# Key-part stacking with fewer DMAs, a re-ordered key layout, and moved waits around the projection PSUM banks

A Trainium2 kernel in raw Bass, reviewed for correctness before it was run.

## The reference

~~~python
import numpy as np
import jax
import jax.numpy as jnp
def _softmax(x, axis=-1):
    return jax.nn.softmax(x, axis=axis)
def _gelu(x):
    return jax.nn.gelu(x, approximate=True)
def _silu(x):
    return jax.nn.silu(x)
def _sigmoid(x):
    return jax.nn.sigmoid(x)
def _layernorm(x, axis=-1, eps=1e-05):
    m = jnp.mean(x, axis=axis, keepdims=True)
    v = jnp.var(x, axis=axis, keepdims=True)
    return (x - m) / jnp.sqrt(v + eps)
def _scatter_add(tgt, idx, src, axis=0):
    return tgt.at[idx].add(src)
def _segment_sum(src, seg, n):
    return jax.ops.segment_sum(src, seg, n)
kernel_name = 'mk_seq_postln_d1_jaxref_r4_6c9aba'
def setup_inputs(seed: int=0):
    np.random.seed(seed)
    _w = jnp.asarray
    def _L0_attn_setup():
        import jax, jax.numpy as jnp
        import numpy as np
        D_MODEL = 256
        N_HEADS = 16
        N_GROUPS = 4
        CONTEXT_LEN = 128
        D_H = D_MODEL // N_HEADS
        GROUP_SIZE = N_HEADS // N_GROUPS
        B, S = (4, 512)
        key = jax.random.key(seed)
        ks = jax.random.split(key, 9)
        s = 0.02
        return {'x': jax.random.normal(ks[0], (B, S, D_MODEL), dtype=jnp.float32), 'Wq': jax.random.normal(ks[1], (D_MODEL, D_MODEL), dtype=jnp.float32) * s, 'bq': jax.random.normal(ks[2], (D_MODEL,), dtype=jnp.float32) * s, 'Wk': jax.random.normal(ks[3], (D_MODEL, N_GROUPS * D_H), dtype=jnp.float32) * s, 'bk': jax.random.normal(ks[4], (N_GROUPS * D_H,), dtype=jnp.float32) * s, 'Wv': jax.random.normal(ks[5], (D_MODEL, N_GROUPS * D_H), dtype=jnp.float32) * s, 'bv': jax.random.normal(ks[6], (N_GROUPS * D_H,), dtype=jnp.float32) * s, 'Wo': jax.random.normal(ks[7], (D_MODEL, D_MODEL), dtype=jnp.float32) * s, 'bo': jax.random.normal(ks[8], (D_MODEL,), dtype=jnp.float32) * s}
    _L0_attn_in = _L0_attn_setup()
    def _L0_ffn_setup():
        import jax, jax.numpy as jnp
        import numpy as np
        DIM = 256
        def _reference_tuple_inner(x, W_r, W_k, W_v, mu_r, mu_k):
            B, T, C = x.shape
            x_prev = jnp.concatenate([jnp.zeros((B, 1, C), x.dtype), x[:, :-1, :]], axis=1)
            xr = mu_r * x + (1.0 - mu_r) * x_prev
            xk = mu_k * x + (1.0 - mu_k) * x_prev
            r = jax.nn.sigmoid(jnp.einsum('btc,dc->btd', xr, W_r))
            k = jnp.einsum('btc,dc->btd', xk, W_k)
            k_act = jnp.square(jax.nn.relu(k))
            out = r * jnp.einsum('btc,dc->btd', k_act, W_v)
            new_state = x[:, -1, :]
            return (out, new_state)
        key = jax.random.key(seed)
        ks = jax.random.split(key, 6)
        B, T, C = (8, 512, DIM)
        x = jax.random.normal(ks[0], (B, T, C), dtype=jnp.float32)
        s = 1.0 / np.sqrt(C)
        W_r = jax.random.uniform(ks[1], (C, C), jnp.float32, -s, s)
        W_k = jax.random.uniform(ks[2], (C, C), jnp.float32, -s, s)
        W_v = jax.random.uniform(ks[3], (C, C), jnp.float32, -s, s)
        mu_r = jax.random.uniform(ks[4], (C,), jnp.float32)
        mu_k = jax.random.uniform(ks[5], (C,), jnp.float32)
        return {'x': x, 'W_r': W_r, 'W_k': W_k, 'W_v': W_v, 'mu_r': mu_r, 'mu_k': mu_k}
    _L0_ffn_in = _L0_ffn_setup()
    _d = {'L0_attn_x': _L0_attn_in['x'], 'L0_attn_Wq': _L0_attn_in['Wq'], 'L0_attn_bq': _L0_attn_in['bq'], 'L0_attn_Wk': _L0_attn_in['Wk'], 'L0_attn_bk': _L0_attn_in['bk'], 'L0_attn_Wv': _L0_attn_in['Wv'], 'L0_attn_bv': _L0_attn_in['bv'], 'L0_attn_Wo': _L0_attn_in['Wo'], 'L0_attn_bo': _L0_attn_in['bo'], 'L0_ffn_W_r': _L0_ffn_in['W_r'], 'L0_ffn_W_k': _L0_ffn_in['W_k'], 'L0_ffn_W_v': _L0_ffn_in['W_v'], 'L0_ffn_mu_r': _L0_ffn_in['mu_r'], 'L0_ffn_mu_k': _L0_ffn_in['mu_k']}
    _x0 = _d['L0_attn_x']
    _d['L0_attn_x'] = jax.random.normal(jax.random.fold_in(jax.random.key(seed), 1), (1, 4096, 256), dtype=_x0.dtype)
    del _x0
    return _d
def reference(L0_attn_x, L0_attn_Wq, L0_attn_bq, L0_attn_Wk, L0_attn_bk, L0_attn_Wv, L0_attn_bv, L0_attn_Wo, L0_attn_bo, L0_ffn_W_r, L0_ffn_W_k, L0_ffn_W_v, L0_ffn_mu_r, L0_ffn_mu_k):
    def _L0_attn_ref(x, Wq, bq, Wk, bk, Wv, bv, Wo, bo):
        import jax, jax.numpy as jnp
        import numpy as np
        D_MODEL = 256
        N_HEADS = 16
        N_GROUPS = 4
        CONTEXT_LEN = 128
        D_H = D_MODEL // N_HEADS
        GROUP_SIZE = N_HEADS // N_GROUPS
        B, S = (4, 512)
        b, s = (x.shape[0], x.shape[1])
        q = (x @ Wq + bq).reshape(b, s, N_GROUPS, GROUP_SIZE, D_H)
        q = jnp.transpose(q, (0, 2, 3, 1, 4))
        k = jnp.transpose((x @ Wk + bk).reshape(b, s, N_GROUPS, D_H), (0, 2, 1, 3))
        v = jnp.transpose((x @ Wv + bv).reshape(b, s, N_GROUPS, D_H), (0, 2, 1, 3))
        scores = jnp.einsum('bghqd,bgkd->bghqk', q, k) / jnp.sqrt(jnp.float32(D_H))
        i = jnp.arange(s)
        j = jnp.arange(s)
        upper = (i - CONTEXT_LEN)[:, None] >= j[None, :]
        lower = i[:, None] < j[None, :]
        mask = upper | lower
        scores = jnp.where(mask, jnp.float32(-1000000000.0), scores)
        att = jax.nn.softmax(scores, axis=-1)
        out = jnp.einsum('bghqk,bgkd->bghqd', att, v)
        out = jnp.transpose(out, (0, 3, 1, 2, 4)).reshape(b, s, D_MODEL)
        return out @ Wo + bo
    def _L0_ffn_ref(x, W_r, W_k, W_v, mu_r, mu_k):
        import jax, jax.numpy as jnp
        import numpy as np
        DIM = 256
        def _reference_tuple_inner(x, W_r, W_k, W_v, mu_r, mu_k):
            B, T, C = x.shape
            x_prev = jnp.concatenate([jnp.zeros((B, 1, C), x.dtype), x[:, :-1, :]], axis=1)
            xr = mu_r * x + (1.0 - mu_r) * x_prev
            xk = mu_k * x + (1.0 - mu_k) * x_prev
            r = jax.nn.sigmoid(jnp.einsum('btc,dc->btd', xr, W_r))
            k = jnp.einsum('btc,dc->btd', xk, W_k)
            k_act = jnp.square(jax.nn.relu(k))
            out = r * jnp.einsum('btc,dc->btd', k_act, W_v)
            new_state = x[:, -1, :]
            return (out, new_state)
        return _reference_tuple_inner(x, W_r, W_k, W_v, mu_r, mu_k)[0]
    x = L0_attn_x
    x = _layernorm(x + _L0_attn_ref(x, L0_attn_Wq, L0_attn_bq, L0_attn_Wk, L0_attn_bk, L0_attn_Wv, L0_attn_bv, L0_attn_Wo, L0_attn_bo), axis=-1)
    x = _layernorm(x + _L0_ffn_ref(x, L0_ffn_W_r, L0_ffn_W_k, L0_ffn_W_v, L0_ffn_mu_r, L0_ffn_mu_k), axis=-1)
    return x
_drawn_inputs = setup_inputs
def setup_inputs(seed=0):
    import zlib
    import numpy as np
    out = dict(_drawn_inputs(seed))
    spreads = {}
    factors = {'L0_attn_Wq': 8.0,
     'L0_attn_bq': 8.0,
     'L0_attn_Wk': 8.0,
     'L0_attn_bk': 8.0,
     'L0_attn_Wv': 5.693,
     'L0_attn_bv': 8.0,
     'L0_attn_Wo': 4.586,
     'L0_attn_bo': 2.925,
     'L0_ffn_W_r': 3.18,
     'L0_ffn_mu_r': 6.398}
    for name, (base, spread) in spreads.items():
        noise = np.random.default_rng([zlib.crc32(name.encode()), seed]).standard_normal(out[name].shape)
        drawn = base * np.exp(spread * noise) if base else spread * noise
        out[name] = jnp.asarray(drawn.astype(out[name].dtype))
    for name, factor in factors.items():
        out[name] = (out[name] * factor).astype(out[name].dtype)
    return out
~~~

## The kernel before

This version passed the check below.

Parts that the change does not touch are left out, as marked.

~~~python
from contextlib import ExitStack
import concourse.bass as bass
from concourse import mybir
F32 = mybir.dt.float32
BF16 = mybir.dt.bfloat16
ALU = mybir.AluOpType
ACT = mybir.ActivationFunctionType
AX_X = mybir.AxisListType.X
P = 128
HEADS = 16
GROUPS = 4
HPG = HEADS // GROUPS
WINDOW = 128
BLK = 128
SUB = 32
NSUB = BLK // SUB
TILE_KEYS = WINDOW + SUB
SB_BLKS = 4
SB = SB_BLKS * BLK
NTILE = GROUPS * NSUB
TPB = 3
NMAXB = -(-NTILE // TPB)
NSCORE = 2 * GROUPS
PARTS = 3
MPARTS = 2
Q_PART = (0, 1, 2, 0, 1, 0)
K_PART = (0, 0, 0, 1, 1, 2)
Q_RUNS = (3, 2, 1)
NREP = len(Q_PART)
VCOL = 32
MASKED = -1e30
RING = 4
EPS = 1e-5
def attention_channel_mix(nc, x_nat, x_feat, w_first, w_rest, out):
    S, D = out.shape[1], out.shape[2]
    DH = D // HEADS
    DKV = GROUPS * DH
    DC = D // P
    NBLK = S // BLK
    NSB = S // SB
    QCH = D // P
    NCH = QCH + 1
    ROWS = NREP * DH
    SCALE = float(DH) ** -0.5
    assert 2 * DKV == P and ROWS == 96 and NBLK % SB_BLKS == 0 and NSB % 2 == 0
    N_COLS = NCH + 2 * DC
    MU_COL = NCH
    assert QCH * 2 == HPG and GROUPS * SUB == BLK
    out_blk = out.rearrange("b (t p) d -> (b t) p d", p=BLK)
    q_dram = nc.dram_tensor("q_parts", [2, SB_BLKS, QCH, PARTS, P, BLK], BF16, kind="Internal").ap()
    k_dram = nc.dram_tensor("k_parts", [PARTS, DKV, S], BF16, kind="Internal").ap()
    SPILLS = 16
    Q_STACKS = 16 * len(Q_RUNS)
    STACKS = 16 * NREP + Q_STACKS
    MAX_IN = 16 * MPARTS
    with ExitStack() as ctx:
        def sb(name, shape, dt=F32):
            return ctx.enter_context(nc.sbuf_tensor(name, shape, dt))
        def bank(name, dt=F32):
            return ctx.enter_context(nc.psum_tensor(name, [P, 512], dt))
        def sem(name):
            return ctx.enter_context(nc.semaphore(name))
        ident = sb("ident", [P, P])
        ident_b = sb("ident_b", [P, P], BF16)
        edge_f = sb("edge_f", [P, 2, SUB])
        edge_mask = sb("edge_mask", [P, 2, SUB], BF16)
        first_f = sb("first_f", [P, NSUB, TILE_KEYS])
        first_mask = sb("first_mask", [P, NSUB, TILE_KEYS], BF16)
        first = sb("first", [P, N_COLS + DC * NCH * P])
        small_cols = first[:, 0:N_COLS]
        wqkv = first[:, N_COLS:].rearrange("p (c n) -> p c n", c=DC)
        rest_w = sb("rest_w", [P, D + DC * D + 3 * DC * D])
        bo_b = rest_w[:, 0:D]
        wo = rest_w[:, D:D + DC * D].rearrange("p (c n) -> p c n", c=DC)
        w_t = rest_w[:, D + DC * D:].rearrange("p (w c n) -> p w c n", w=3, c=DC)
        minus_half = sb("minus_half", [P, 2])
        edge_k = sb("edge_k", [P, GROUPS, 2 * RING * NSUB, SUB], BF16)
        warm = sb("warm", [P, 1])
        idle_rows = sb("idle_rows", [P, 512], BF16)
        x_in = sb("x_in", [P, 2, SB_BLKS, D])
        x_bo = sb("x_bo", [P, 4, D])
        x_t = sb("x_t", [P, 2, DC, SB])
        kv_proj = sb("kv_proj", [P, SB])
        rest = sb("rest", [P, NCH, SB])
        parts_k = sb("parts_k", [P, PARTS, SB], BF16)
        parts_q = sb("parts_q", [P, SB_BLKS, QCH, PARTS, BLK], BF16)
        qs = sb("qs", [P, 2, SB_BLKS, HPG, GROUPS, BLK], BF16)
        ks = sb("ks", [P, 2, GROUPS, WINDOW + SB], BF16)
        vals = sb("vals", [P, 2, SB_BLKS, GROUPS, VCOL])
        q_tiles = sb("q_tiles", [P, 2, NTILE, HPG * SUB], BF16)
        neg_max = sb("neg_max", [P, NTILE])
        max_parts = sb("max_parts", [P, NTILE, MPARTS], BF16)
        max_rows = sb("max_rows", [P, 2, SUB], BF16)
        probs = sb("probs", [P, 2, NSCORE, HPG * BLK])
        att_q = sb("att_q", [P, HPG * NSUB, VCOL])
        recip = sb("recip", [P, HPG * NSUB])
        att = sb("att", [P, NSUB, HPG, DH])
        att_c = sb("att_c", [P, DC, BLK])
        y1 = sb("y1", [P, D])
# ... lines 100 to 106 left out
        x2 = sb("x2", [P, 3, D])
        x2_t = sb("x2_t", [P, DC, 1 + SB])
        diff = sb("diff", [P, DC, BLK])
        mix = sb("mix", [P, 2, DC, BLK])
# ... lines 111 to 135 left out
        s_proj = sem("s_proj")
        s_pcp = sem("s_pcp")
        s_vtr = sem("s_vtr")
        s_val = sem("s_val")
# ... lines 140 to 145 left out
        s_stack = sem("s_stack")
        s_stack0 = sem("s_stack0")
        s_stack_head = sem("s_stack_head")
        s_stack_rest = sem("s_stack_rest")
        s_spill_k0 = sem("s_spill_k0")
        s_spill_q0 = sem("s_spill_q0")
        s_xt_head = sem("s_xt_head")
        s_tiles = sem("s_tiles")
        s_maxsc = sem("s_maxsc")
        s_max = sem("s_max")
        s_mx = sem("s_mx")
        s_maxrow = sem("s_maxrow")
        s_maxin = [sem("s_maxin0"), sem("s_maxin1")]
        s_score = sem("s_score")
        s_exp = sem("s_exp")
        s_prob = sem("s_prob")
        s_av = sem("s_av")
        s_att_q = sem("s_att_q")
        s_recip = sem("s_recip")
        s_att = sem("s_att")
        s_att_c = sem("s_att_c")
        s_wo_ps = sem("s_wo_ps")
        s_y1 = sem("s_y1")
        s_y2 = sem("s_y2")
        s_ln = [sem("s_ln1"), sem("s_ln2")]
        s_rstd = [sem("s_rstd1"), sem("s_rstd2")]
        s_shift = [sem("s_shift1"), sem("s_shift2")]
        s_x2 = sem("s_x2")
        s_x2tr = sem("s_x2tr")
        s_x2t = sem("s_x2t")
        s_x2p = sem("s_x2p")
        s_diff = sem("s_diff")
        s_mix = sem("s_mix")
        s_r = sem("s_r")
        s_k = sem("s_k")
        s_tanh = sem("s_tanh")
        s_relu = sem("s_relu")
        s_act_k = sem("s_act_k")
        s_v = sem("s_v")
        s_gated = sem("s_gated")
        s_out = sem("s_out")
        s_store = [sem("s_store0"), sem("s_store1")]
        def on(u):
            return 0 <= u < NBLK
        def ahead(u, first=2):
            return u % SB_BLKS == 0 and first <= u // SB_BLKS < NSB
        def of_piece(p):
            return (0, 0, BLK) if p == 0 else (0, BLK, SB) if p == 1 else (p - 1, 0, SB)
        def part(p, m, a):
            s, c0, c1 = of_piece(p)
            if m == 0:
                return by_block(parts_k[:, a, c0:c1])
            return parts_q[:, c0 // BLK:c1 // BLK, m - 1, a]
        def by_block(ap):
            return ap.rearrange("p (j t) -> p j t", t=BLK)
        def loaded(s):
            return (s // 2 + 1) * 16
        def feat_here(p):
            return (s_xt_head, 16) if p == 0 else (s_xt[(p - 1) % 2], loaded(p - 1))
        def spilled_k(p):
            return (s_spill_k0, 16) if p == 0 else (s_spill_k, p * 16)
        def spilled_q(p):
            return (s_spill_q0, SPILLS) if p == 0 else (s_spill_q, p * SPILLS)
        def stacked(t):
            j, s = t % SB_BLKS, t // SB_BLKS
            if s == 0:
                return (s_stack_rest if j else s_stack_head, STACKS)
            return (s_stack, s * Q_STACKS) if j else (s_stack0, s * STACKS)
        def scored(t, i):
            if t == 0:
                return i // 2 + 1
            return t * NSCORE - NSCORE // 2 + i + 1
        def half_of(t):
            return range(NSCORE) if t else range(1, NSCORE, 2)
        def max_bank(t, i):
            if t % SB_BLKS in (1, 2, 3) and t:
                return (max_ps[0], max_ps[1], proj_ps)[i % 3]
            return max_ps[i % 2]
        block = ctx.enter_context(nc.Block())
        @block.sync
        def _(sp):
            def load_feat(p):
                s, c0, c1 = of_piece(p)
                if s >= 2:
                    sp.wait_ge(s_proj, (p - 1) * NCH)
                    sp.nop(nofuse=True)
                sp.dma_start(x_t[:, s % 2, :, c0:c1], x_feat[s][:, :, c0:c1]).then_inc(feat_here(p)[0], 16)
            def load_nat(s):
                if s >= 2:
                    sp.wait_ge(s_xbo, (s - 1) * SB_BLKS)
                    sp.nop(nofuse=True)
                sp.dma_start(x_in[:, s % 2], x_nat[s]).then_inc(s_x[s % 2], 16)
            def spill_q(p):
                s, c0, c1 = of_piece(p)
                sp.wait_ge(s_lo, p * NCH + NCH)
                sp.nop(nofuse=True)
                sp.dma_start(q_dram[s % 2, c0 // BLK:c1 // BLK].rearrange("j m a p t -> p (j m a) t"),
                             parts_q[:, c0 // BLK:c1 // BLK].rearrange("p j m a t -> p (j m a) t")
                             ).then_inc(spilled_q(p)[0], 16)
            def spill_k(p):
                s, c0, c1 = of_piece(p)
                sp.wait_ge(s_lo, p * NCH + 1)
                sp.nop(nofuse=True)
                sp.dma_start(k_dram[:, :, bass.ds(s * SB + c0, c1 - c0)].rearrange("a p t -> p a t"),
                             parts_k[0:DKV, :, c0:c1]).then_inc(spilled_k(p)[0], 16)
            def stack_k(p):
                s, c0, c1 = of_piece(p)
                sp.wait_ge(*spilled_k(p))
                if s >= 2:
                    sp.wait_ge(s_score, scored((s - 1) * SB_BLKS - 1, NSCORE - 1))
                sp.nop(nofuse=True)
                for rep in range(NREP):
                    src = k_dram[K_PART[rep]].rearrange("(g d) t -> d g t", d=DH)
                    rows = slice(rep * DH, (rep + 1) * DH)
                    if s == 0:
                        sp.dma_start(ks[rows, 0, :, WINDOW + c0:WINDOW + c1],
                                     src[:, :, c0:c1]).then_inc(s_stack_rest if p else s_stack_head, 16)
                    else:
                        sp.dma_start(ks[rows, s % 2],
                                     src[:, :, bass.ds(s * SB - WINDOW, WINDOW + SB)]).then_inc(s_stack0, 16)
            def stack_q(p, lo, hi):
                s = of_piece(p)[0]
                sp.wait_ge(*spilled_q(p))
                if s >= 2:
                    sp.wait_ge(s_score, scored((s - 1) * SB_BLKS - 1, NSCORE - 1))
                row = 0
                for run in Q_RUNS:
                    sp.dma_start(qs[row:row + run * DH, s % 2, lo:hi].rearrange("r j (m x) g t -> r (j m) (x g t)", m=QCH),
                                 q_dram[s % 2, lo:hi, :, 0:run].rearrange("j m a (d y) t -> (a d) (j m) (y t)", d=DH)
                                 ).then_inc(stacked(s * SB_BLKS + lo)[0], 16)
                    row += run * DH
            def max_in(t):
                sp.wait_ge(s_maxrow, t + 1)
                sp.nop(nofuse=True)
                for a in range(MPARTS):
                    sp.dma_start(qs[ROWS + a:ROWS + a + 1, t // SB_BLKS % 2, t % SB_BLKS].rearrange("a h g t -> a (h g t)"),
                                 max_rows[a::MPARTS, t % 2]).then_inc(s_maxin[t % 2], 16)
            def store(t):
                sp.wait_ge(s_out, t + 1)
                sp.nop(nofuse=True)
                sp.dma_start(out_blk[t], out_t[:, t % 2]).then_inc(s_store[t % 2], 16)
            load_feat(0)
            load_feat(1)
            load_nat(0)
            load_feat(2)
            spill_k(0)
            spill_q(0)
            spill_k(1)
            stack_k(0)
            spill_q(1)
            stack_k(1)
            stack_q(1, 1, SB_BLKS)
            spill_k(2)
            max_in(0)
            load_nat(1)
            sp.dma_start(rest_w[:, :], w_rest).then_inc(s_restw, 16)
            max_in(1)
            load_feat(3)
            spill_q(2)
            max_in(2)
            stack_k(2)
            stack_q(2, 0, 1)
            max_in(3)
            stack_q(2, 1, SB_BLKS)
            load_feat(4)
# ... lines 311 to 342 left out
            for buf in range(2):
                sp.wait_ge(s_store[buf], 16 * (NBLK // 2) + 1)
                sp.nop(nofuse=True)
        @block.gpsimd
        def _(pool):
# ... lines 348 to 355 left out
            def low_part(p, m):
                s, c0, c1 = of_piece(p)
                pool.wait_ge(s_mid, p * NCH + m + 1)
                nc.gpsimd.tensor_tensor(part(p, m, 2), by_block(rest[:, m, c0:c1]), part(p, m, 1),
                                        ALU.subtract).then_inc(s_lo, 1)
            def mask(t, i):
                if t == 0 and i % 2 == 0:
                    return
                pool.wait_ge(s_exp, scored(t, i))
                pool.nop(nofuse=True)
                v = probs[:, t % 2, i].rearrange("p (h q) -> p h q", q=BLK)
                sign = 1 if i % 2 else -1
                nc.gpsimd.affine_select(out=v, in_=v, compare_op=ALU.is_ge if i % 2 else ALU.is_gt, fill=0.0,
                                        base=0, pattern=[[0, HPG], [sign, BLK]],
                                        channel_multiplier=-sign).then_inc(s_prob, 1)
# ... lines 371 to 386 left out
            def constants():
# ... lines 388 to 394 left out
                nc.gpsimd.affine_select(out=first_f[:, :, :], in_=first_f[:, :, :], compare_op=ALU.is_ge, fill=MASKED,
                                        base=-WINDOW, pattern=[[SUB, NSUB], [1, TILE_KEYS]],
                                        channel_multiplier=0).then_inc(s_const, 1)
                pool.wait_ge(s_ident, 1)
                for h in range(HPG):
                    q = slice(h * SUB, (h + 1) * SUB)
                    pool.wait_ge(s_const, 5 + h)
                    nc.gpsimd.affine_select(out=first_f[q, :, WINDOW:], in_=first_f[q, :, WINDOW:],
                                            compare_op=ALU.is_ge, fill=MASKED, base=0, pattern=[[0, NSUB], [-1, SUB]],
                                            channel_multiplier=1).then_inc(s_const, 1)
# ... lines 405 to 537 left out
        def _(act):
            def high_part(p, m):
                s, c0, c1 = of_piece(p)
                ps = head_banks[p][m] if p < 2 else proj_ps
                act.wait_ge(s_proj, p * NCH + m + 1)
                if s:
                    if m:
                        act.wait_ge(s_spill_q, (p - 1) * SPILLS)
                    else:
                        act.wait_ge(s_spill_k, (p - 1) * 16)
                    if p == 2:
                        act.wait_ge(*(spilled_q(0) if m else spilled_k(0)))
                nc.scalar.activation(part(p, m, 0), by_block(ps[:, 0:c1 - c0]), ACT.Identity,
                                     bias=small_cols[:, m:m + 1]).then_inc(s_hi, 1)
                if m == 0:
                    if s:
                        act.wait_ge(s_vtr, p)
                    nc.scalar.activation(kv_proj[:, c0:c1], ps[:, 0:c1 - c0], ACT.Identity,
                                         bias=small_cols[:, 0:1]).then_inc(s_pcp, 1)
            def middle_part(p, m):
                s, c0, c1 = of_piece(p)
                act.wait_ge(s_rest, p * NCH + m + 1)
                nc.scalar.copy(part(p, m, 1), by_block(rest[:, m, c0:c1])).then_inc(s_mid, 1)
            def edge_keys(t):
                j, s = t % SB_BLKS, t // SB_BLKS
                act.wait_ge(*stacked(t if s == 0 else s * SB_BLKS))
                if t >= RING:
                    act.wait_ge(s_maxsc, (t - RING + 2) * NMAXB)
                slot = edge_k[0:ROWS].rearrange("r g (e n b) k -> r g e n (b k)", e=2, b=NSUB)
                keys = ks[0:ROWS, s % 2, :, WINDOW + j * BLK:WINDOW + (j + 1) * BLK]
                nc.scalar.copy(slot[:, :, :, t % RING], keys.unsqueeze(2).to_broadcast([ROWS, GROUPS, 2, BLK])
                               ).then_inc(s_edge, 1)
            def exps(t, i):
                if t == 0 and i % 2 == 0:
                    return
                act.wait_ge(s_score, scored(t, i))
                if i <= 1 and t >= 2:
# ... lines 575 to 615 left out
            def stack_first():
                act.wait_ge(*spilled_q(0))
                row = 0
                for run in Q_RUNS:
                    act.dma_start(qs[row:row + run * DH, 0, 0].rearrange("r (m x) g t -> r m (x g t)", m=QCH),
                                  q_dram[0, 0, :, 0:run].rearrange("m a (d y) t -> (a d) m (y t)", d=DH)
                                  ).then_inc(s_stack_head, 16)
                    row += run * DH
            load_first()
            high_part(0, 0)
# ... lines 626 to 758 left out
            tanh(27)
            exps(30, 5)
            x2_t_copy(28)
            exps(30, 6)
            relu(27)
            exps(30, 7)
            exps(31, 0)
            square(27)
            exps(31, 1)
            exps(31, 2)
            exps(31, 3)
            exps(31, 4)
            second_norm(26)
            exps(31, 5)
            first_norm(29)
            tanh(28)
            x2_t_copy(29)
            exps(31, 6)
            exps(31, 7)
            relu(28)
            square(28)
            first_norm(30)
            tanh(29)
            x2_t_copy(30)
            second_norm(27)
            relu(29)
            square(29)
            first_norm(31)
            tanh(30)
            x2_t_copy(31)
            second_norm(28)
            relu(30)
            square(30)
            second_norm(29)
            tanh(31)
            relu(31)
            square(31)
            second_norm(30)
            second_norm(31)
        @block.vector
        def _(dve):
            def rest_part(p, m):
                s, c0, c1 = of_piece(p)
                ps = head_banks[p][m] if p < 2 else proj_ps
                dve.wait_ge(s_hi, p * NCH + m + 1)
                if m == 0:
                    dve.wait_ge(s_pcp, p + 1)
                if s:
                    dve.wait_ge(s_lo, p * NCH - NCH + m + 1)
                nc.vector.scalar_tensor_tensor(out=by_block(rest[:, m, c0:c1]), in0=by_block(ps[:, 0:c1 - c0]),
                                               scalar=small_cols[:, m:m + 1], in1=part(p, m, 0),
                                               op0=ALU.add, op1=ALU.subtract).then_inc(s_rest, 1)
            def val_copy(p):
                s, c0, c1 = of_piece(p)
                dve.wait_ge(s_vtr, p + 1)
                if s >= 2:
                    dve.wait_ge(s_av, s * SB_BLKS - 3)
                nc.vector.tensor_copy(vals[:, s % 2, c0 // BLK:c1 // BLK, :, 0:DH],
                                      proj_ps[:, c0:c1].rearrange("p (j x g d) -> p j x g d", x=2, g=GROUPS, d=DH)[:, :, 1]
                                      ).then_inc(s_val, 1)
            def tile_q(t):
                s, j = t // SB_BLKS, t % SB_BLKS
                if j < 2:
                    dve.wait_ge(*stacked(t))
                if t >= 2:
                    dve.wait_ge(s_maxsc, (t - 1) * NMAXB)
                nc.vector.tensor_copy(q_tiles[0:ROWS, j % 2].rearrange("r n (h q) -> r n h q", q=SUB),
                                      qs[0:ROWS, s % 2, j].rearrange("r h g (n q) -> r (g n) h q", q=SUB)
                                      ).then_inc(s_tiles, 1)
            def tile_max(t, i):
                n = min(TPB, NTILE - TPB * i)
                dve.wait_ge(s_maxsc, t * NMAXB + i + 1)
                nc.vector.tensor_reduce(neg_max[:, TPB * i:TPB * i + n],
                                        max_bank(t, i)[:, 0:n * TILE_KEYS].rearrange("p (n k) -> p n k", k=TILE_KEYS),
                                        AX_X, ALU.max, negate=True).then_inc(s_max, 1)
            def turn_max(t):
                dve.wait_ge(s_max, t * NMAXB + NMAXB)
                nc.vector.tensor_copy(max_parts[:, :, 0], neg_max[:, :]).then_inc(s_mx, 1)
                dve.wait_ge(s_mx, t * 2 + 1)
                nc.vector.tensor_tensor(max_parts[:, :, 1], neg_max[:, :], max_parts[:, :, 0], ALU.subtract).then_inc(s_mx, 1)
                dve.wait_ge(s_mx, t * 2 + 2)
                if t >= 2:
                    dve.wait_ge(s_maxin[t % 2], t // 2 * MAX_IN)
                nc.vector.transpose(max_rows[:, t % 2], max_parts[:, :, :].rearrange("p n a -> p (n a)")).then_inc(s_maxrow, 1)
            def moments(t, i, y, y_done, stats):
                dve.wait_ge(y_done, t + 1)
                nc.vector.bn_stats(stats[:, :], y[:, :]).then_inc(s_ln[i], 1)
                dve.wait_ge(s_ln[i], t * 3 + 1)
                dve.nop(nofuse=True)
                nc.vector.bn_aggr(mv[:, i], stats[:, :]).then_inc(s_ln[i], 1)
                dve.wait_ge(s_ln[i], t * 3 + 2)
                nc.vector.tensor_scalar(var[:, i:i + 1], mv[:, i, 1:2], EPS, None, ALU.add).then_inc(s_ln[i], 1)
            def token_before(t):
                if t and t % SB_BLKS == 0:
                    dve.wait_ge(s_x2t, t)
                    nc.vector.tensor_copy(x2_t[:, :, 0:1], x2_t[:, :, SB:SB + 1]).then_inc(s_x2p, 1)
            def mixed(t, w):
                dve.wait_ge(s_diff, t + 1)
                if t:
                    dve.wait_ge(s_k if w else s_r, t)
                k0 = t % SB_BLKS * BLK
                for c in range(DC):
# ... lines 861 to 881 left out
            def normalise(t):
                dve.wait_ge(s_att_q, t + 1)
                nc.vector.reciprocal(recip[:, :].unsqueeze(2), att_q[:, :, DH:DH + 1]).then_inc(s_recip, 1)
                dve.wait_ge(s_recip, t + 1)
                nc.vector.tensor_tensor(att[:, :, :, :].rearrange("p n h d -> p h n d"),
                                        att_q[:, :, 0:DH].rearrange("p (h n) d -> p h n d", n=NSUB),
                                        recip[:, :].rearrange("p (h n) -> p h n", n=NSUB).unsqueeze(3)
                                        .to_broadcast([P, HPG, NSUB, DH]), ALU.mult).then_inc(s_att, 1)
            def turn_in(t):
                dve.wait_ge(s_att, t + 1)
# ... lines 892 to 905 left out
            def key_zeros():
                nc.vector.memset(ks[0:ROWS, 0, :, 0:WINDOW], 0.0).then_inc(s_zero, 1)
            def key_ones():
                nc.vector.memset(ks[ROWS:P], 1.0).then_inc(s_ones, 1)
            def other_zeros():
                nc.vector.memset(vals[:, :, :, :, DH:DH + 1], 1.0).then_inc(s_zero, 1)
                nc.vector.memset(vals[:, :, :, :, DH + 1:], 0.0).then_inc(s_zero, 1)
                nc.vector.memset(x2_t[:, :, 0:1], 0.0).then_inc(s_zero, 1)
                for buf in range(2):
# ... lines 915 to 922 left out
            def mask_rows():
# ... lines 924 to 929 left out
                for role in range(2):
                    nc.vector.tensor_copy(edge_k[ROWS:P, :, role * RING * NSUB:(role + 1) * RING * NSUB],
                                          edge_mask[ROWS:P, role].unsqueeze(1).unsqueeze(1)
                                          .to_broadcast([SUB, GROUPS, RING * NSUB, SUB])).then_inc(s_rows, 1)
            key_ones()
            rest_part(0, 0)
# ... lines 936 to 1103 left out
            token_before(30)
            turn_out(30)
            normalise(30)
            turn_in(30)
            second_moments(27)
            first_residual(30)
            gate(28)
            first_moments(30)
            mixed(29, 0)
            mixed(29, 1)
            turn_out(31)
            normalise(31)
            turn_in(31)
            mixed(30, 0)
            second_residual(28)
            first_residual(31)
            first_moments(31)
            gate(29)
            second_moments(28)
            mixed(30, 1)
            second_residual(29)
            second_moments(29)
            mixed(31, 0)
            gate(30)
            mixed(31, 1)
            second_residual(30)
            second_moments(30)
            gate(31)
            second_residual(31)
            second_moments(31)
            token_before(31)
        @block.tensor
        def _(pe):
            def project_chunk(p, m):
                s, c0, c1 = of_piece(p)
                ps = head_banks[p][m] if p < 2 else proj_ps
                if m == 0:
                    if p == 0:
                        pe.wait_ge(s_first, 16)
                    pe.wait_ge(*feat_here(p))
                if m == 0 and p == 2:
                    pe.wait_ge(s_val, p)
                elif m == 0 and p >= 3:
                    pe.wait_ge(s_max, (s * SB_BLKS - 4) * NMAXB)
                elif m == 1 and p >= 2:
                    pe.wait_ge(s_rest, p * NCH + 1)
                elif m == 2 and p >= 2:
                    pe.wait_ge(s_max, (s * SB_BLKS - 2) * NMAXB)
                for c in range(DC):
                    ins = nc.tensor.matmul(ps[:, 0:c1 - c0], wqkv[:, c, m * P:(m + 1) * P], x_t[:, s % 2, c, c0:c1],
                                           start=(c == 0), stop=(c == DC - 1))
                ins.then_inc(s_proj, 1)
            def v_turn(p):
                s, c0, c1 = of_piece(p)
                if p == 0:
                    pe.wait_ge(s_ident, 1)
                pe.wait_ge(s_pcp, p + 1)
                if p == 0:
                    pe.wait_ge(s_rest, p * NCH + 1)
                elif p == 1:
                    pe.wait_ge(s_val, p)
                elif p >= 2:
                    pe.wait_ge(s_max, (s * SB_BLKS - 1) * NMAXB)
                for b in range(c0 // BLK, c1 // BLK):
                    ins = nc.tensor.transpose(proj_ps[:, b * BLK:(b + 1) * BLK],
                                              kv_proj[:, b * BLK:(b + 1) * BLK], ident[:, :])
                ins.then_inc(s_vtr, 1)
            def max_scores(t, i):
                j, s = t % SB_BLKS, t // SB_BLKS
                if i == 0:
                    if t == 0:
                        pe.wait_ge(s_zero, 4)
                        pe.wait_ge(s_masks, 2)
                    pe.wait_ge(s_tiles, t + 1)
                earlier = [k for k in range(i) if max_bank(t, k) is max_bank(t, i)]
                if earlier:
                    pe.wait_ge(s_max, t * NMAXB + earlier[-1] + 1)
                elif max_bank(t, i) is not proj_ps:
                    if t:
                        pe.wait_ge(s_max, (t - 1) * NMAXB + max(k for k in range(NMAXB) if max_bank(t - 1, k) is max_bank(t, i)) + 1)
                elif j == 1 and s < NSB - 1:
                    pe.wait_ge(s_rest, s * NCH + 8)
                elif j == 1 and s == NSB - 1:
                    pe.wait_ge(s_max, t * NMAXB - 6)
                elif j == 2 and s < NSB - 1:
                    pe.wait_ge(s_rest, s * NCH + 9)
                elif j == 2 and s == NSB - 1:
                    pe.wait_ge(s_max, t * NMAXB)
                elif j == 3 and s < NSB - 1:
                    pe.wait_ge(s_val, s + 3)
                elif j == 3 and s == NSB - 1:
# ... lines 1195 to 1201 left out
                for k, tile in enumerate(tiles):
# ... lines 1203 to 1205 left out
                    if t:
                        nc.tensor.matmul(dst[:, SUB:WINDOW], q_tiles[0:ROWS, j % 2, tile],
                                         ks[0:ROWS, s % 2, g, k0 + SUB:k0 + WINDOW], start=(k == 0), stop=False,
                                         skip_group_check=True)
                        a, b = (t - 1) % RING * NSUB + n, (RING + t % RING) * NSUB + n
                        ins = nc.tensor.matmul(dst.rearrange("p (e k) -> p e k", k=SUB)[:, 0::NSUB],
                                               q_tiles[:, j % 2, tile], edge_k[:, g, a:b + 1:b - a], start=False,
                                               stop=(k == len(tiles) - 1), skip_group_check=True)
                    else:
                        nc.tensor.matmul(dst, ident_b[:, :], first_mask[:, n], start=(k == 0), stop=False,
                                         skip_group_check=True)
                        ins = nc.tensor.matmul(dst, q_tiles[0:ROWS, j % 2, tile], ks[0:ROWS, s % 2, g, k0:k0 + TILE_KEYS],
                                               start=False, stop=(k == len(tiles) - 1), skip_group_check=True)
                ins.then_inc(s_maxsc, 1)
            def score(t, i):
                if t == 0 and i % 2 == 0:
                    return
                j, s, g = t % SB_BLKS, t // SB_BLKS, i // 2
                if i == 1 and t == 0:
# ... lines 1225 to 1229 left out
                elif i > 1:
                    pe.wait_ge(s_exp, scored(t, i) - 1)
                k0 = j * BLK + (WINDOW if i % 2 else 0)
                nc.tensor.matmul(score_ps[i % 2][:, :].rearrange("p (h q) -> p h q", q=BLK),
                                 ks[0:ROWS + MPARTS, s % 2, g, k0:k0 + BLK], qs[0:ROWS + MPARTS, s % 2, j, :, g, :],
                                 start=True, stop=True).then_inc(s_score, 1)
            def values(t, half):
                if half == 0:
                    if t in (0, 1) or t % SB_BLKS == 0:
                        pe.wait_ge(s_val, 1 + t if t < 2 else t // SB_BLKS + 2)
                    if t == 0:
                        pe.wait_ge(s_rest, 6)
# ... lines 1242 to 1245 left out
                if b >= 0:
                    for g in range(GROUPS):
                        ins = nc.tensor.matmul(av_ps[g * VCOL:(g + 1) * VCOL, :], vals[:, b // SB_BLKS % 2, b % SB_BLKS, g, :],
                                               probs[:, t % 2, 2 * g + half], start=(half == 0 or t == 0),
# ... lines 1250 to 1482 left out
            score(31, 1)
            score(31, 2)
            second_product(27)
            score(31, 3)
            score(31, 4)
            values(30, 0)
            score(31, 5)
            values(30, 1)
            r_product(28)
            turn_x2(29)
            score(31, 6)
            score(31, 7)
            k_product(28)
            output_product(30)
            second_product(28)
            values(31, 0)
            values(31, 1)
            r_product(29)
            turn_x2(30)
            k_product(29)
            output_product(31)
            second_product(29)
            r_product(30)
            turn_x2(31)
            k_product(30)
            second_product(30)
            r_product(31)
            k_product(31)
            second_product(31)
def _columns(a, n):
    return a.reshape(n, P).T
def kernel(**inputs):
    import numpy as np
    import concourse.bacc as bacc
    from concourse.bass_utils import run_bass_kernel_spmd
    def given(name):
        return np.asarray(inputs[name])
    x = given("L0_attn_x")
    B, S, D = x.shape
    DH = D // HEADS
    NSB, DC = B * S // SB, D // P
    x_nat = x.reshape(NSB, SB_BLKS, P, D).transpose(0, 2, 1, 3)
    x_feat = x.reshape(NSB, SB, DC, P).transpose(0, 3, 2, 1)
    def by_lane(a):
        return a.reshape(a.shape[:-1] + (GROUPS, 2, 2, DH)).swapaxes(-4, -3).swapaxes(-3, -1).reshape(a.shape)
    wqkv = np.concatenate([given("L0_attn_Wk"), given("L0_attn_Wv"), by_lane(given("L0_attn_Wq"))], axis=1)
    cols = [given("L0_attn_bk"), given("L0_attn_bv"), by_lane(given("L0_attn_bq")), given("L0_ffn_mu_r"),
            given("L0_ffn_mu_k")]
    cols = np.concatenate(cols)
    w_first = np.concatenate([_columns(cols, cols.size // P)]
                             + [wqkv[c * P:(c + 1) * P] for c in range(DC)], axis=1)
    wo = given("L0_attn_Wo").reshape(GROUPS, 2, 2, DH, D).swapaxes(0, 1).reshape(D, D)
    halves = [wo] + [given(n).T for n in ("L0_ffn_W_r", "L0_ffn_W_k", "L0_ffn_W_v")]
    w_rest = np.concatenate([np.broadcast_to(given("L0_attn_bo"), (P, D))]
                            + [w[c * P:(c + 1) * P] for w in halves for c in range(DC)], axis=1)
    nc = bacc.Bacc("TRN2", target_bir_lowering=False, num_devices=1)
    arrays, args = {}, []
    for name, a in (("x_nat", x_nat), ("x_feat", x_feat), ("w_first", w_first), ("w_rest", w_rest)):
        arrays[name] = np.ascontiguousarray(a)
        args.append(nc.dram_tensor(name, a.shape, mybir.dt.from_np(a.dtype), kind="ExternalInput").ap())
    args.append(nc.dram_tensor("out_0", x.shape, F32, kind="ExternalOutput").ap())
    attention_channel_mix(nc, *args)
    r = run_bass_kernel_spmd(nc, [arrays], core_ids=[0])
    return r.results[0]["out_0"]
~~~

## The change

The key parts are stored in reverse order and the key columns are permuted to dimension-major, so that one DMA per run of parts fills the stacked key rows. This takes three DMAs per piece instead of six and mirrors what the query side already does. The wait on the second ScalarE read of the key/value projection moves from VectorE's `rest_part` to the TensorE chunk that overwrites the bank. VectorE can then start the remainder as soon as the high part exists.

~~~diff
--- before.py
+++ after.py
@@ -23,9 +23,9 @@
 NSCORE = 2 * GROUPS
 PARTS = 3
 MPARTS = 2
 Q_PART = (0, 1, 2, 0, 1, 0)
-K_PART = (0, 0, 0, 1, 1, 2)
+K_PART = (2, 1, 0, 1, 0, 0)
 Q_RUNS = (3, 2, 1)
 NREP = len(Q_PART)
 VCOL = 32
 MASKED = -1e30
@@ -50,9 +50,9 @@
     q_dram = nc.dram_tensor("q_parts", [2, SB_BLKS, QCH, PARTS, P, BLK], BF16, kind="Internal").ap()
     k_dram = nc.dram_tensor("k_parts", [PARTS, DKV, S], BF16, kind="Internal").ap()
     SPILLS = 16
     Q_STACKS = 16 * len(Q_RUNS)
-    STACKS = 16 * NREP + Q_STACKS
+    STACKS = 2 * Q_STACKS
     MAX_IN = 16 * MPARTS
     with ExitStack() as ctx:
         def sb(name, shape, dt=F32):
             return ctx.enter_context(nc.sbuf_tensor(name, shape, dt))
@@ -193,9 +193,9 @@
             return (0, 0, BLK) if p == 0 else (0, BLK, SB) if p == 1 else (p - 1, 0, SB)
         def part(p, m, a):
             s, c0, c1 = of_piece(p)
             if m == 0:
-                return by_block(parts_k[:, a, c0:c1])
+                return by_block(parts_k[:, PARTS - 1 - a, c0:c1])
             return parts_q[:, c0 // BLK:c1 // BLK, m - 1, a]
         def by_block(ap):
             return ap.rearrange("p (j t) -> p j t", t=BLK)
         def loaded(s):
@@ -253,17 +253,17 @@
                 sp.wait_ge(*spilled_k(p))
                 if s >= 2:
                     sp.wait_ge(s_score, scored((s - 1) * SB_BLKS - 1, NSCORE - 1))
                 sp.nop(nofuse=True)
-                for rep in range(NREP):
-                    src = k_dram[K_PART[rep]].rearrange("(g d) t -> d g t", d=DH)
-                    rows = slice(rep * DH, (rep + 1) * DH)
-                    if s == 0:
-                        sp.dma_start(ks[rows, 0, :, WINDOW + c0:WINDOW + c1],
-                                     src[:, :, c0:c1]).then_inc(s_stack_rest if p else s_stack_head, 16)
-                    else:
-                        sp.dma_start(ks[rows, s % 2],
-                                     src[:, :, bass.ds(s * SB - WINDOW, WINDOW + SB)]).then_inc(s_stack0, 16)
+                cols = slice(0, WINDOW + SB) if s else slice(WINDOW + c0, WINDOW + c1)
+                lo = s * SB - WINDOW if s else c0
+                done = s_stack0 if s else s_stack_rest if p else s_stack_head
+                row = 0
+                for run in Q_RUNS:
+                    sp.dma_start(ks[row:row + run * DH, s % 2, :, cols],
+                                 k_dram[PARTS - run:].rearrange("a (d g) t -> (a d) g t", g=GROUPS)
+                                 [:, :, bass.ds(lo, cols.stop - cols.start)]).then_inc(done, 16)
+                    row += run * DH
             def stack_q(p, lo, hi):
                 s = of_piece(p)[0]
                 sp.wait_ge(*spilled_q(p))
                 if s >= 2:
@@ -800,10 +800,8 @@
             def rest_part(p, m):
                 s, c0, c1 = of_piece(p)
                 ps = head_banks[p][m] if p < 2 else proj_ps
                 dve.wait_ge(s_hi, p * NCH + m + 1)
-                if m == 0:
-                    dve.wait_ge(s_pcp, p + 1)
                 if s:
                     dve.wait_ge(s_lo, p * NCH - NCH + m + 1)
                 nc.vector.scalar_tensor_tensor(out=by_block(rest[:, m, c0:c1]), in0=by_block(ps[:, 0:c1 - c0]),
                                                scalar=small_cols[:, m:m + 1], in1=part(p, m, 0),
@@ -1145,8 +1143,9 @@
                     pe.wait_ge(s_val, p)
                 elif m == 0 and p >= 3:
                     pe.wait_ge(s_max, (s * SB_BLKS - 4) * NMAXB)
                 elif m == 1 and p >= 2:
+                    pe.wait_ge(s_pcp, p + 1)
                     pe.wait_ge(s_rest, p * NCH + 1)
                 elif m == 2 and p >= 2:
                     pe.wait_ge(s_max, (s * SB_BLKS - 2) * NMAXB)
                 for c in range(DC):
@@ -1524,10 +1523,12 @@
     x_nat = x.reshape(NSB, SB_BLKS, P, D).transpose(0, 2, 1, 3)
     x_feat = x.reshape(NSB, SB, DC, P).transpose(0, 3, 2, 1)
     def by_lane(a):
         return a.reshape(a.shape[:-1] + (GROUPS, 2, 2, DH)).swapaxes(-4, -3).swapaxes(-3, -1).reshape(a.shape)
-    wqkv = np.concatenate([given("L0_attn_Wk"), given("L0_attn_Wv"), by_lane(given("L0_attn_Wq"))], axis=1)
-    cols = [given("L0_attn_bk"), given("L0_attn_bv"), by_lane(given("L0_attn_bq")), given("L0_ffn_mu_r"),
+    def by_dim(a):
+        return a.reshape(a.shape[:-1] + (GROUPS, DH)).swapaxes(-2, -1).reshape(a.shape)
+    wqkv = np.concatenate([by_dim(given("L0_attn_Wk")), given("L0_attn_Wv"), by_lane(given("L0_attn_Wq"))], axis=1)
+    cols = [by_dim(given("L0_attn_bk")), given("L0_attn_bv"), by_lane(given("L0_attn_bq")), given("L0_ffn_mu_r"),
             given("L0_ffn_mu_k")]
     cols = np.concatenate(cols)
     w_first = np.concatenate([_columns(cols, cols.size // P)]
                              + [wqkv[c * P:(c + 1) * P] for c in range(DC)], axis=1)
~~~

## The check

The check is the build for the chip, then a run in the instruction-level simulator with its race detector on. The run must end, and the outputs must be finite and agree with the reference within bounds. The ways it can end:

A. it passes
B. a data race: two accesses to the same memory (SBUF, PSUM or DRAM) that nothing orders, a PSUM bank conflict among them
C. a semaphore race: a wait that different increments can meet, or an increment or clear that is not ordered with a wait and can change what the wait sees
D. deadlock or hang: instructions wait on each other for ever, whether the build finds the cycle, the simulator stops, or the run times out
E. NaN or inf turns up in an output or on the way
F. wrong values: finite, but they differ from the reference by more than the check allows
G. a read of memory that was never written or still holds another tile's data, or an access out of bounds
H. the build refuses the kernel: no space, an operand or instruction that the hardware rules do not allow, or a check of the builder such as low-precision accumulation
I. the chip stops the program with an error

## The review, before the run

**Part pairing: safe.** `part(p, 0, a)` now puts part a in slot 2-a, so slots 0, 1, 2 hold parts 2, 1, 0. `k_dram[PARTS - run:]` gives (2,1,0), (1,0), (0) for runs 3, 2, 1. Against `Q_PART = (0,1,2,0,1,0)` the pairs are q0k2, q1k1, q2k0, q0k1, q1k0, q0k0. These are the same six products as before. The high, middle, remainder and low steps all go through `part`, so writers and readers agree.

**Layout: safe.** `by_dim` puts key column g*16+d at d*4+g, for both `Wk` and `bk`. The source pattern `a (d g) t -> (a d) g t` reads it back. The merge is legal: the step of `a` is 64·S and the 16 values of `d` step 4·S. Values keep their order, so the `x g d` split in `val_copy` still holds.

**Coverage: safe.** Rows 0–47, 48–79 and 80–95 fill all 96 rows. Columns are `WINDOW + c0 : WINDOW + c1` for s = 0 and the full 640 from s·512-128 afterwards. Shapes match, for example [48, 4, 640] on both sides.

**Semaphore counts: safe.**
- `STACKS` is 2·48 = 96.
- `s_stack_head`: 48 from `stack_k(0)` and 48 from `stack_first`.
- `s_stack_rest`: 48 from `stack_k(1)` and 48 from `stack_q(1, 1, SB_BLKS)`.
- `s_stack0`: 48 + 48 per later superblock, so s·96 is exact.
- `s_stack` keeps s·48.

The gates on `spilled_k(p)` and `s_score` are unchanged, so DRAM read-after-write and reuse of `ks` are ordered as before.

**Overwriting the projection bank: safe.**
- For p ≥ 2, `project_chunk(p, 1)` now waits for both `s_pcp` ≥ p+1 and `s_rest` ≥ 3p+1. Both ScalarE reads and the VectorE read are therefore finished.
- `v_turn` still waits for `s_pcp`, which covers `kv_proj` and, at p = 0, the bank.
- For the second head piece, `v_turn(1)` waits for `s_pcp` ≥ 2. `project_chunk(2, 0)` needs `s_val` ≥ 2, and SP issues `max_in(0)` only after `spill_k(2)`. The first scores therefore come after that wait on TensorE, even where an omitted wait names only `s_rest`.
- The first max scores follow the key and query spill and stack chain, which covers piece 0.

**Deadlock: none found.** TensorE already waited on the same ScalarE copy through `s_rest`. That copy needs only `s_vtr` ≥ p, an earlier TensorE step.

**Least trusted: `rest_part(p, 0)` without `dve.wait_ge(s_pcp, p + 1)`.** ScalarE reads `ps` twice in `high_part(p, 0)`: once for the high part (`s_hi`), then for `kv_proj` (`s_pcp`). VectorE now starts its read of the same bank after `s_hi`, alongside the second ScalarE read. Nothing orders the two, and they will overlap on every piece.

No byte is written by either, so the values are correct whichever goes first. The Trainium skill's "PSUM — Partial Sum Buffer" page, however, counts a ScalarE read beside a VectorE read of one bank and quadrant as a collision on the chip.

The result turns on whether the race detector counts two reads of one bank. The existing code guards writes at bank level: `v_turn(1)` waits for `s_val` although its columns differ from those `val_copy(0)` reads. That shows care over write-against-read only. No visible line shows that two reads are refused. The old VectorE wait may only have made `s_rest` stand for all readers, which is the role the new TensorE wait takes over.

**Numerics.** The contraction order inside the 96 rows changes, with fp32 accumulation and the same products. No effect near the bounds is expected.

Chances: A 51%, B 40%, C 2%, D 1%, E 0.5%, F 2%, G 1%, H 2%, I 0.5%.

Forecast: A.

## The result

The version failed with a data race.

~~~text
PsumBankConflict: PSUM bank conflict (core 0): DVE READ(proj_ps) and the earlier Activation READ(proj_ps) both use PSUM bank 7, partitions 0-31, and nothing orders them: the earlier instruction is Activation instruction #3 and engine DVE is only synchronized with Activation instructions through #2. Two engines may not access one 2048-byte PSUM bank within the same 32-partition quadrant at the same time, reads included and whether or not their bytes overlap (here partitions 0-127 on Activation and 0-127 on DVE): the bank is one single-ported RAM per partition and the hardware does not arbitrate. On trn2 the NEFF runs to completion and NRT reports TRAINIUM_NC_ERROR_TYPE_PSUM_COLLISION (NRT_EXEC_COMPLETED_WITH_ERR, code 1004), a colliding read can return corrupted data and a colliding Activation or DVE write is mostly dropped; measured for every pairing of a PE write, an Activation read or write and a DVE read or write in one block, clean across quadrants and across banks. Order the two with a semaphore wait, or put them on different banks. (neuron-cc's scheduler fences such pairs, in a pass concourse does not run; Tile serializes the accesses to each PSUM bank.)
Prior Instruction I-1802 : ACT Activation out=[dt.float32@kv_proj_set:[[512, 128], [1, 128]]] in=[dt.float32@proj_ps_set:[[512, 128], [1, 128]], dt.float32@first_set:[[775, 128], [1, 1]], 1, 0] func=ActivationFunctionType.Identity  update:S[s_pcp]++1
Current Instruction I-3176 : DVE TensorScalarPtr wait:S[s_hi]>=1 out=[dt.float32@rest_set:[[1536, 128], [1, 128]]] in=[dt.float32@proj_ps_set:[[512, 128], [1, 128]], dt.float32@first_set:[[775, 128], [1, 1]], dt.bfloat16@parts_k_set+1024:[[1536, 128], [1, 128]]] op0=AluOpType.add reverse0=False op1=AluOpType.subtract reverse1=False apply_transpose=False is_tensor_scalar_addr=False is_scalar_tensor_tensor=True is_tensor_tensor_scan=False negate_second_output=False  update:S[s_rest]++1
~~~

## The repair

A later version passed the same check. Against the failing version:

~~~diff
--- before.py
+++ after.py
@@ -543,27 +543,31 @@
                 if s:
                     if m:
                         act.wait_ge(s_spill_q, (p - 1) * SPILLS)
                     else:
                         act.wait_ge(s_spill_k, (p - 1) * 16)
                     if p == 2:
                         act.wait_ge(*(spilled_q(0) if m else spilled_k(0)))
                 nc.scalar.activation(part(p, m, 0), by_block(ps[:, 0:c1 - c0]), ACT.Identity,
                                      bias=small_cols[:, m:m + 1]).then_inc(s_hi, 1)
-                if m == 0:
-                    if s:
-                        act.wait_ge(s_vtr, p)
-                    nc.scalar.activation(kv_proj[:, c0:c1], ps[:, 0:c1 - c0], ACT.Identity,
-                                         bias=small_cols[:, 0:1]).then_inc(s_pcp, 1)
+                if m == 0 and p >= 2:
+                    act.wait_ge(s_vtr, p)
+                    kv_copy(p, ps)
+            def kv_copy(p, ps):
+                s, c0, c1 = of_piece(p)
+                nc.scalar.activation(kv_proj[:, c0:c1], ps[:, 0:c1 - c0], ACT.Identity,
+                                     bias=small_cols[:, 0:1]).then_inc(s_pcp, 1)
             def middle_part(p, m):
                 s, c0, c1 = of_piece(p)
                 act.wait_ge(s_rest, p * NCH + m + 1)
                 nc.scalar.copy(part(p, m, 1), by_block(rest[:, m, c0:c1])).then_inc(s_mid, 1)
+                if m == 0 and p < 2:
+                    kv_copy(p, head_banks[p][0])
             def edge_keys(t):
                 j, s = t % SB_BLKS, t // SB_BLKS
                 act.wait_ge(*stacked(t if s == 0 else s * SB_BLKS))
                 if t >= RING:
                     act.wait_ge(s_maxsc, (t - RING + 2) * NMAXB)
                 slot = edge_k[0:ROWS].rearrange("r g (e n b) k -> r g e n (b k)", e=2, b=NSUB)
                 keys = ks[0:ROWS, s % 2, :, WINDOW + j * BLK:WINDOW + (j + 1) * BLK]
                 nc.scalar.copy(slot[:, :, :, t % RING], keys.unsqueeze(2).to_broadcast([ROWS, GROUPS, 2, BLK])
                                ).then_inc(s_edge, 1)
@@ -795,18 +799,20 @@
             square(31)
             second_norm(30)
             second_norm(31)
         @block.vector
         def _(dve):
             def rest_part(p, m):
                 s, c0, c1 = of_piece(p)
                 ps = head_banks[p][m] if p < 2 else proj_ps
                 dve.wait_ge(s_hi, p * NCH + m + 1)
+                if m == 0 and p >= 2:
+                    dve.wait_ge(s_pcp, p + 1)
                 if s:
                     dve.wait_ge(s_lo, p * NCH - NCH + m + 1)
                 nc.vector.scalar_tensor_tensor(out=by_block(rest[:, m, c0:c1]), in0=by_block(ps[:, 0:c1 - c0]),
                                                scalar=small_cols[:, m:m + 1], in1=part(p, m, 0),
                                                op0=ALU.add, op1=ALU.subtract).then_inc(s_rest, 1)
             def val_copy(p):
                 s, c0, c1 = of_piece(p)
                 dve.wait_ge(s_vtr, p + 1)
                 if s >= 2:
@@ -1138,19 +1144,18 @@
                 if m == 0:
                     if p == 0:
                         pe.wait_ge(s_first, 16)
                     pe.wait_ge(*feat_here(p))
                 if m == 0 and p == 2:
                     pe.wait_ge(s_val, p)
                 elif m == 0 and p >= 3:
                     pe.wait_ge(s_max, (s * SB_BLKS - 4) * NMAXB)
                 elif m == 1 and p >= 2:
-                    pe.wait_ge(s_pcp, p + 1)
                     pe.wait_ge(s_rest, p * NCH + 1)
                 elif m == 2 and p >= 2:
                     pe.wait_ge(s_max, (s * SB_BLKS - 2) * NMAXB)
                 for c in range(DC):
                     ins = nc.tensor.matmul(ps[:, 0:c1 - c0], wqkv[:, c, m * P:(m + 1) * P], x_t[:, s % 2, c, c0:c1],
                                            start=(c == 0), stop=(c == DC - 1))
                 ins.then_inc(s_proj, 1)
             def v_turn(p):
                 s, c0, c1 = of_piece(p)
~~~

## Which parts matter

Each of these was run through the same check:

- only the part of the repair at lines 552 to 556 (from `if m == 0:`) of the failing version: deadlocked ("DeadlockException: Deadlock detected! / simulate(): machine quiescent with 21 timeline(s) still parked — deadlock: /   core 0 I-1819: parked on SemWait { wait: SyncWait { sync_type: semaphore, id: 115, ant_name: Some("s_proj"), wait_mode: sem_ge_imm, wait_value: Some(6), wait_reg: None }, receive_overhead_ns: 8 }")
- only the part of the repair at lines 804 to 804 (from `if s:`) of the failing version: failed with a data race, as before
- only the part of the repair at lines 1147 to 1147 (from `pe.wait_ge(s_pcp, p + 1)`) of the failing version: failed with a data race, as before
- the repair without its part at lines 561 to 561 (from `def edge_keys(t):`) of the failing version: deadlocked ("DeadlockException: Deadlock detected! / simulate(): machine quiescent with 21 timeline(s) still parked — deadlock: /   core 0 I-1819: parked on SemWait { wait: SyncWait { sync_type: semaphore, id: 115, ant_name: Some("s_proj"), wait_mode: sem_ge_imm, wait_value: Some(6), wait_reg: None }, receive_overhead_ns: 8 }")
- the repair without its part at lines 804 to 804 (from `if s:`) of the failing version: failed with a data race, as before
- the repair without its part at lines 1147 to 1147 (from `pe.wait_ge(s_pcp, p + 1)`) of the failing version: passed the check

## Why

**The fault.** `high_part(p, 0)` on ScalarE reads the projection bank twice. The first `nc.scalar.activation` writes `part(p, 0, 0)` and increments `s_hi`. The second writes `kv_proj[:, c0:c1]` and increments `s_pcp`.

VectorE's `rest_part(p, 0)` reads the same bank as `in0=by_block(ps[:, 0:c1 - c0])`. In the passing version two lines kept it behind the second ScalarE read: `if m == 0:` and `dve.wait_ge(s_pcp, p + 1)`. The change deleted them, leaving `dve.wait_ge(s_hi, p * NCH + m + 1)` and, for p ≥ 2, a wait on `s_lo` that concerns the piece before.

**The message.** The VectorE instruction waits on `S[s_hi]>=1`. With NCH = 3, `p * NCH + m + 1 = 1` means p = 0, m = 0, and its 128 columns match piece 0. The prior instruction is the ScalarE write to `kv_proj` that updates `s_pcp`, Activation instruction #3. VectorE is synchronized "through #2", which fits the high-part copy that raised `s_hi`.

Both read `proj_ps`, bank 7, on partitions 0-127. No bytes are written to the bank by either; the conflict is between two reads of one bank and quadrant. For p ≥ 2 the added `pe.wait_ge(s_pcp, p + 1)`, beside the kept wait on `s_rest`, orders TensorE's overwrite behind both readers, but it does not order the readers against each other.

**The repair.** It orders the pair in two ways.
- For p ≥ 2 it restores `dve.wait_ge(s_pcp, p + 1)`, so VectorE reads after both ScalarE reads.
- For p < 2 it moves the `kv_proj` copy into `middle_part`, after `act.wait_ge(s_rest, p * NCH + m + 1)`. The order becomes high part, VectorE remainder, middle part, `kv_copy`.

Both are real orderings, so the fault is cured and not silenced.

**What the runs decide.**
- Only the VectorE wait: still a data race. Pieces 0 and 1 remain unordered.
- Everything except the VectorE wait: still a data race. By the code, p ≥ 2 is then the unordered case; the printed result does not give the place.
- Only the change to `high_part`, or the whole repair without the call in `middle_part`: deadlock. `kv_copy` is then never called for p < 2.
- Everything except removing the TensorE wait: passes. That removal is unrelated. Once VectorE waits on `s_pcp`, `s_rest` at `p * NCH + 1` already implies it for p ≥ 2.
- Only that removal: still a data race.

In the deadlocks, `v_turn(0)` on TensorE waits for `s_pcp` ≥ 1. The only remaining increments come from `high_part(p, 0)` with p ≥ 2. Each sits after `act.wait_ge(s_vtr, p)`, which needs `v_turn(0)` and `v_turn(1)` first. Neither side can move. The parked `s_proj` ≥ 6 wait fits TensorE stopping there before its sixth chunk. That part of TensorE's program is left out, and the engine of I-1819 is not named.

The reversed part order, `by_dim`, the three-DMA stacking and `STACKS` are untouched by the repair and are in the version that passed.

**A smaller repair, not run.** Restoring the two deleted lines for every p would order the readers as in the version before the change, which passed. The runs do not say which later pieces would have raised a conflict in the failing version, because the check stopped at piece 0.

## On a chip

It would do harm on a chip if the two reads overlap in time, which is likely because VectorE is released just as ScalarE starts its second read of the bank. The Trainium skill's "PSUM — Partial Sum Buffer" page reports that a ScalarE read beside a VectorE read of one bank and quadrant raised `PSUM_COLLISION` in every measured execute, with status 1004 and mostly wrong data in the reads. The tool message names the same error and status and says that a colliding read can return corrupted data; no chip run of this kernel is shown.

## The review in hindsight

The review found the exact line, the two readers and the missing order, wrote that "Nothing orders the two, and they will overlap on every piece", and then forecast A at 51% against 40% for B.

The step that went wrong is "No visible line shows that two reads are refused." The review had just cited the skill page that counts such a pair as a collision, then assumed without support that the detector might be laxer than the chip.

It also offered that "The old VectorE wait may only have made `s_rest` stand for all readers". Piece 0 speaks against this. There the next TensorE write to `proj_ps`, in `v_turn(0)`, already waits on `s_pcp` itself. `rest_part` does not touch `kv_proj`, so at p = 0 the pair that the deleted wait was visibly needed for is the two bank reads. The waits in `v_turn(0)` point to this before any run; the definition of `head_banks` is left out, and the tool message confirms that piece 0 uses `proj_ps`.

Its checks of part pairing, layout, coverage and counts agree with the later passing version, which keeps those changes.

## What to carry to other kernels

When a wait between ScalarE and VectorE is removed, list every access each engine makes to the PSUM bank, reads included, and ask what still orders each pair. A semaphore raised by the first of two reads does not cover the second. Moving the wait to the engine that overwrites the bank can keep the overwrite behind the reads, but leaves two readers free to collide, and colliding reads can return wrong data. If one read is moved behind a later step instead, make sure its increment is still issued on every trip that someone waits for.
